# A change to a kernel

A Trainium2 kernel in raw Bass. Each change is traced through the code before it is run; then its result is given, and at the end why.

## The inputs

From the reference program:

~~~python
kernel_name = 'mk_recurrent_d2_jaxref_r8_8d0fa4'
~~~

The reference program's inputs, by name, type and shape:

~~~text
L0_attn_x: float32 [16, 256, 128]
L0_attn_Wq: float32 [128, 128]
L0_attn_Wk: float32 [128, 128]
L0_attn_Wv: float32 [128, 128]
L0_attn_Wf1: float32 [128, 16]
L0_attn_Wf2: float32 [16, 128]
L0_attn_Wbeta: float32 [128, 8]
L0_attn_Wog1: float32 [128, 16]
L0_attn_Wog2: float32 [16, 128]
L0_attn_norm_w: float32 [128]
L0_attn_Wo: float32 [128, 128]
L0_ffn_gate_w: float32 [64, 128]
L0_ffn_gate_bias: float32 [64]
L0_ffn_We_gate: float32 [64, 128, 64]
L0_ffn_We_up: float32 [64, 128, 64]
L0_ffn_We_down: float32 [64, 64, 128]
L0_ffn_Ws_gate: float32 [128, 64]
L0_ffn_Ws_up: float32 [128, 64]
L0_ffn_Ws_down: float32 [64, 128]
L1_attn_wq: float32 [128, 32]
L1_attn_bq: float32 [32]
L1_attn_wqc: float32 [32, 0]
L1_attn_bqc: float32 [0]
L1_attn_wqr: float32 [128, 128]
L1_attn_bqr: float32 [128]
L1_attn_wkv: float32 [128, 32]
L1_attn_bkv: float32 [32]
L1_attn_wkr: float32 [128, 128]
L1_attn_bkr: float32 [128]
L1_attn_wkc: float32 [32, 0]
L1_attn_bkc: float32 [0]
L1_attn_wv: float32 [32, 128]
L1_attn_bv: float32 [128]
L1_attn_wo: float32 [128, 128]
L1_attn_bo: float32 [128]
L1_ffn_gate: float32 [128, 16]
L1_ffn_W1: float32 [16, 128, 256]
L1_ffn_b1: float32 [16, 256]
L1_ffn_W2: float32 [16, 256, 128]
L1_ffn_b2: float32 [16, 128]
~~~

## The kernel

This version passes the check below. Parts that the changes do not touch are left out, as marked.

~~~python
from contextlib import ExitStack
import numpy as np
import concourse.bass as bass
from concourse import mybir
F32 = mybir.dt.float32
F32R = mybir.dt.float32r
BF16 = mybir.dt.bfloat16
ALU = mybir.AluOpType
ACT = mybir.ActivationFunctionType
AX = mybir.AxisListType
P = 128
B, N, D = 16, 256, 128
TP = 32
# ... lines 14 to 16 left out
BS = P // TP
LN_EPS = 1e-5
H0, HD0 = 8, 16
ZC = 5 * HD0 + 1
ZW = H0 * ZC
ZQ, ZK, ZV, ZF, ZG, ZB = 0, 16, 32, 48, 64, 80
# ... lines 23 to 31 left out
E1, F1, K1 = 16, 256, 3
class Count:
    def __init__(self, tile, per_tile):
        self.base, self.per_tile, self.n = tile * per_tile, per_tile, 0
    def next(self, k=1):
        self.n += k
        return self.base + self.n
    def check(self):
        assert self.n == self.per_tile, (self.n, self.per_tile)
def layer0(nc, d, scratch, sem):
    z_dram, y_dram, g_dram = scratch
    with ExitStack() as ctx:
# ... lines 44 to 91 left out
        zr = [sb(f"zr{i}", [P, TP, ZC]) for i in range(2)]
        am = sb("am", [P, TP, HD0])
        prod = sb("prod", [P, TP, HD0])
# ... lines 95 to 136 left out
        s_ev = sem("moe_slot_copied")
        s_h1 = sem("moe_product_ready")
        s_h = sem("moe_hidden_ready")
        s_dn = sem("moe_hidden_used")
        s_s0 = sem("state_zeroed")
        s_y_ps = sem("moe_out_in_psum")
        s_y = sem("moe_out_copied")
        s_g_ps = sem("moe_outT_in_psum")
        s_g = sem("gate_ready")
        s_gst = sem("gate_stored")
        s_sig = sem("z_sigmoid_done")
        s_silu = sem("z_silu_done")
        s_kk = sem("k_squares_summed")
        s_kn = sem("k_norm_ready")
        s_pr = sem("prep_chain")
        s_st = sem("recurrence_step")
        s_po = sem("post_chain")
        s_yy = sem("y_squares_summed")
        s_yn = sem("y_norm_ready")
# ... lines 156 to 162 stand in the diff
        CH = 16
        chunks = [(w, c) for c in range(E0 // CH) for w in (0, 1)] + [(2, 0)]
        block = ctx.enter_context(nc.Block())
        @block.sync
        def _(sp):
            xr = d["L0_attn_x"].rearrange("(s b) (t n) d -> t b n s d", b=BS, n=TP)
            def load_x(t):
                for b in range(BS):
                    src = xr[bass.ds(t, 1), b].rearrange("o n s d -> (o n) s d")
                    sp.dma_start(x_sb[TP * b:TP * (b + 1), :, :], src).then_inc(s_x, 16)
            load_x(0)
            sp.dma_start(ident[:, :], d["c_ident"]).then_inc(s_small, 16)
            sp.dma_start(onehot[:, :], d["c_onehot"]).then_inc(s_small, 16)
            sp.dma_start(tri[:, :], d["c_tri"].rearrange("(o c) -> o c", o=1).to_broadcast([P, G0 * G0])).then_inc(s_small, 16)
            sp.dma_start(bias64[:, :], d["L0_ffn_gate_bias"].rearrange("(o c) -> o c", o=1).to_broadcast([P, E0])).then_inc(s_small, 16)
            sp.dma_start(wf1[:, 0, :], d["L0_attn_Wf1"]).then_inc(s_small, 16)
            sp.dma_start(wf1[:, 1, :], d["L0_attn_Wog1"]).then_inc(s_small, 16)
            sp.dma_start(wf2[:, 0, :], d["L0_attn_Wf2"]).then_inc(s_small, 16)
            sp.dma_start(wf2[:, 1, :], d["L0_attn_Wog2"]).then_inc(s_small, 16)
# ... lines 182 to 186 left out
            for k, (w, c) in enumerate(chunks):
# ... lines 188 to 190 left out
                if w < 2:
                    src = d[names[w]][c * CH:(c + 1) * CH].rearrange("e i f -> i e f")
                    sp.dma_start(dst[:, 0:CH * F0].rearrange("p (e f) -> p e f", e=CH), src).then_inc(s_stage[k % 3], 16)
# ... lines 194 to 198 left out
            def pass_z(t, par):
# ... lines 200 to 205 left out
                sp.dma_start(zr[par][:, :, :], z_dram[bass.ds(t, 1)].rearrange("o s b h n c -> (o s b h) n c")).then_inc(s_zld, 16)
# ... lines 207 to 232 left out
        def _(pool):
            pool.memset(eps[:, 0:1], LN_EPS).then_inc(s_eps, 1)
            pool.memset(eps[:, 1:2], RNN_EPS).then_inc(s_eps, 1)
            for k, (w, c) in enumerate(chunks):
# ... lines 237 to 239 left out
                for m, (hi, lo, at, n, off) in enumerate(parts):
                    src = stages[k % 3][:, off:off + n]
                    pool.tensor_scalar(hi[:, at:at + n], src, 1.0, 1.0, ALU.mult, ALU.mult).then_inc(s_hi_tmp, 1)
                    pool.wait_ge(s_hi_tmp, k + 1 + m)
                    pool.tensor_tensor(lo[:, at:at + n], src, hi[:, at:at + n].bitcast(F32), ALU.subtract).then_inc(s_split, 1)
# ... lines 245 to 260 left out
        def _(act):
            act.wait_ge(s_eps, 2)
            act.wait_ge(s_small, SMALL * 16)
            act.activation(wp[:, :, ZB], wbeta[:, :], ACT.Copy).then_inc(s_w12, 1)
# ... lines 265 to 286 left out
            def recurrence_inputs(t, par):
                act.wait_ge(s_zld, t * 16 + 16)
                act.activation(zr[par][:, :, ZF:ZC], zr[par][:, :, ZF:ZC], ACT.Sigmoid).then_inc(s_sig, 1)
                act.activation(zr[par][:, :, ZQ:ZF], zr[par][:, :, ZQ:ZF], ACT.Silu).then_inc(s_silu, 1)
            def key_norm(t):
                act.wait_ge(s_kk, t + 1)
                act.activation(coef[:, 0, :], coef[:, 0, :], ACT.Sqrt, bias=eps[:, 1:2]).then_inc(s_kn, 1)
            def tile(t, par, ahead):
# ... lines 295 to 298 left out
                for r in range(SLOTS):
                    p, what = r // 3, r % 3
                    n = P if p < PAIRS else F0
                    if ahead and r == NORM_SLOT:
                        norm(t + 1)
                    if ahead and r == 3 * PROJECT_PAIR:
                        project(t + 1, 1 - par)
                    if ahead and r == INPUT_SLOT:
# ... lines 307 to 316 left out
                act.wait_ge(s_yy, t + 1)
                act.activation(coef[:, 5, :], coef[:, 5, :], ACT.Sqrt, bias=eps[:, 1:2], scale=1.0 / HD0).then_inc(s_yn, 1)
                if ahead:
# ... lines 320 to 330 left out
        def _(pe):
# ... lines 332 to 345 left out
            def project(t, par):
# ... lines 347 to 351 left out
                for s in range(NS):
                    if s >= 2:
                        pe.wait_ge(s_zc, t * NS + (s - 1))
                    xs = slice(P * s, P * (s + 1))
# ... lines 356 to 360 left out
                for s in range(NS):
                    xs = slice(P * s, P * (s + 1))
                    last = split3(pb[:, 0, E0 * s:E0 * (s + 1)], xt_hi[par][:, xs], xt_lo[par][:, xs], wr_hi[:, :], wr_lo[:, :], first=(s == 0))
                last.then_inc(s_lg, 1)
            def experts(t, par, ahead):
# ... lines 366 to 386 left out
                for p in range(PAIRS + 1):
                    if ahead and p == PROJECT_PAIR:
# ... lines 389 to 393 left out
                    for what, (w_hi, w_lo) in enumerate(((wg_hi, wg_lo), (wu_hi, wu_lo))):
                        r = 3 * p + what
                        slot_free(r)
                        if p < PAIRS:
                            at = slice(2 * F0 * p, 2 * F0 * (p + 1))
                            last = split3(pb[:, r % 4, :], w_hi[:, at], w_lo[:, at], xt_hi[par][:, :], xt_lo[par][:, :])
                        else:
                            at = slice(E0 * F0, (E0 + 1) * F0)
# ... lines 402 to 422 left out
        def _(dve):
# ... lines 424 to 433 left out
            dve.tensor_tensor(wp_lo[:, :], wpf, wp_hi[:, :].bitcast(F32), ALU.subtract).then_inc(s_wp, 1)
            dve.tensor_tensor(wr_lo[:, :], pb[:, 1, 0:E0], wr_hi[:, :].bitcast(F32), ALU.subtract).then_inc(s_wp, 1)
            dve.wait_ge(s_s0, 1)
            def layer_norm(t, par, stage):
                if stage == 0:
                    dve.wait_ge(s_x, (t + 1) * (16 * BS))
                    dve.tensor_reduce(stat[:, 0, :], x_sb[:, :, :], AX.X, ALU.add).then_inc(s_ln, 1)
# ... lines 441 to 443 left out
                    dve.tensor_tensor(xc[:, :, :], x_sb[:, :, :], over(stat[:, 1, :], D), ALU.add).then_inc(s_xc, 1)
                elif stage == 1:
                    dve.wait_ge(s_sq, t + 1)
                    dve.tensor_reduce(stat[:, 2, :], xn[:, :, :], AX.X, ALU.add).then_inc(s_var, 1)
                elif stage == 2:
# ... lines 449 to 452 left out
                else:
                    dve.wait_ge(s_xth, t + 1)
                    dve.tensor_tensor(xt_lo[par][:, :], pb[:, 0, :], xt_hi[par][:, :].bitcast(F32), ALU.subtract).then_inc(s_xtl, 1)
            def route(t):
                c = Count(t, ROUTE)
                dve.wait_ge(s_sc, t + 1)
                dve.tensor_tensor(biased[:, :, :], scores[:, :, :], bias64[:, :].unsqueeze(1).to_broadcast([P, NS, E0]), ALU.add).then_inc(s_rt, 1)
# ... lines 460 to 466 left out
                dve.tensor_tensor(group_score[:, :, :], tog[:, :, :, 0], tog[:, :, :, 1], ALU.add).then_inc(s_rt, 1)
# ... lines 468 to 476 left out
                dve.tensor_tensor(cmp_gt[:, :, :, :], cmp_gt[:, :, :, :], cmp_eq[:, :, :, :], ALU.add).then_inc(s_rt, 1)
                dve.wait_ge(s_rt, c.next())
                dve.tensor_reduce(penalty[:, :, :], cmp_gt[:, :, :, :], AX.X, ALU.add).then_inc(s_rt, 1)
# ... lines 480 to 483 left out
                dve.tensor_tensor(m4, biased[:, :, :].rearrange("p s (g e) -> p s g e", g=G0), over(penalty[:, :, :], EG0), ALU.add).then_inc(s_rt, 1)
# ... lines 485 to 491 left out
                    dve.match_replace(replaced[:, s, :], top8[:, s, :], masked[:, s, :], 2 * NEG).then_inc(s_rt, 1)
                dve.wait_ge(s_rt, c.next(NS))
                dve.tensor_tensor(replaced[:, :, :], replaced[:, :, :], masked[:, :, :], ALU.not_equal).then_inc(s_rt, 1)
                dve.wait_ge(s_rt, c.next())
                dve.tensor_tensor(cw[:, :, :], replaced[:, :, :], scores[:, :, :], ALU.mult).then_inc(s_rt, 1)
                dve.wait_ge(s_rt, c.next())
                dve.tensor_reduce(cw_sum[:, :], cw[:, :, :], AX.X, ALU.add).then_inc(s_rt, 1)
                dve.wait_ge(s_rt, c.next())
                dve.tensor_scalar(cw_sum[:, :], cw_sum[:, :], 1e-20, None, ALU.add).then_inc(s_rt, 1)
                dve.wait_ge(s_rt, c.next())
                dve.reciprocal(cw_sum[:, :], cw_sum[:, :]).then_inc(s_rt, 1)
                dve.wait_ge(s_rt, c.next())
                dve.tensor_scalar(cw_sum[:, :], cw_sum[:, :], ROUTE_SCALE, None, ALU.mult).then_inc(s_rt, 1)
                dve.wait_ge(s_rt, c.next())
                dve.tensor_tensor(cw[:, :, :], cw[:, :, :], over(cw_sum[:, :], E0), ALU.mult).then_inc(s_rt, 1)
                dve.wait_ge(s_rt, c.next())
                dve.tensor_copy(cws[:, :, 0:E0], cw[:, :, :]).then_inc(s_rt, 1)
                dve.wait_ge(s_rt, c.next())
                dve.tensor_tensor(cws[:, :, E0:2 * E0], cw[:, :, :], cws[:, :, 0:E0].bitcast(F32), ALU.subtract).then_inc(s_cws, 1)
                c.check()
# ... lines 512 to 529 stand in the diff
                dve.wait_ge(s_pr, c.next())
                dve.tensor_tensor(am[:, :, :], prod[:, :, :], over(neg_beta, HD0), ALU.mult).then_inc(s_pr, 1)
                dve.wait_ge(s_pr, c.next())
                for out, a, b in ((w1_to_r, am[:, :, :], k), (w1_to_o, am[:, :, :], q), (r_to_o, k, q)):
                    dve.tensor_tensor(prod[:, :, :], a, b, ALU.mult).then_inc(s_pr, 1)
                    dve.wait_ge(s_pr, c.next())
                    dve.tensor_reduce(out, prod[:, :, :], AX.X, ALU.add).then_inc(s_pr, 1)
                    dve.wait_ge(s_pr, c.next())
                dve.tensor_tensor(w1_to_r, w1_to_r, neg_beta, ALU.mult).then_inc(s_pr, 1)
                dve.wait_ge(s_pr, c.next())
                c.check()
            fs, ks, kfs, qfs = (ra[:, j] for j in range(4))
            state, part = rs[:, 0], rs[:, 1]
            def step(t, par, n):
                q, k, v, f, g = fields(par)
                at = t * (STEPS * TP) + STEPS * n
                row = lambda ap: ap[:, n:n + 1, :].to_broadcast([P, HD0, HD0])
                w1, w2, w3, r = (wh[:, n, j, :] for j in range(4))
                dve.wait_ge(s_st, at - 1 if n else at)
                dve.tensor_tensor(fs, row(f), state, ALU.mult).then_inc(s_st, 1)
# ... lines 550 to 553 left out
                dve.tensor_reduce(w1, ks, AX.X, ALU.add).then_inc(s_st, 1)
                dve.wait_ge(s_st, at + 3)
                dve.tensor_reduce(w2, kfs, AX.X, ALU.add).then_inc(s_st, 1)
                dve.wait_ge(s_st, at + 4)
                dve.scalar_tensor_tensor(out=r, in0=w1, scalar=w1_to_r[:, n:n + 1], in1=v[:, n, :],
                                         op0=ALU.mult, op1=ALU.add).then_inc(s_st, 1)
                dve.tensor_tensor(x1[:, :, :], row(am), over(w1, HD0), ALU.mult).then_inc(s_st, 1)
                dve.wait_ge(s_st, at + 6)
                dve.scalar_tensor_tensor(out=r, in0=w2, scalar=neg_beta[:, n:n + 1], in1=r,
                                         op0=ALU.mult, op1=ALU.add).then_inc(s_st, 1)
                dve.wait_ge(s_st, at + 7)
                dve.tensor_tensor(part, fs, x1[:, :, :], ALU.add).then_inc(s_st, 1)
# ... lines 566 to 568 left out
                dve.wait_ge(s_st, at + 10)
                dve.tensor_tensor(state, part, x2[:, :, :], ALU.add).then_inc(s_st, 1)
                dve.wait_ge(s_st, at + 11)
                dve.tensor_reduce(w3, qfs, AX.X, ALU.add).then_inc(s_st, 1)
            def finish(t, par):
                q, k, v, f, g = fields(par)
                c = Count(t, POST)
                w1, w3, r = (wh[:, :, j, :] for j in (0, 2, 3))
                dve.wait_ge(s_st, (t + 1) * (STEPS * TP))
                dve.tensor_tensor(prod[:, :, :], w1, over(w1_to_o, HD0), ALU.mult).then_inc(s_po, 1)
                dve.wait_ge(s_po, c.next())
                dve.wait_ge(s_yst, t * 16)
                dve.tensor_tensor(yo[:, :, :], prod[:, :, :], w3, ALU.add).then_inc(s_po, 1)
                dve.tensor_tensor(am[:, :, :], r, over(r_to_o, HD0), ALU.mult).then_inc(s_po, 1)
                dve.wait_ge(s_po, c.next(2))
                dve.tensor_tensor(yo[:, :, :], yo[:, :, :], am[:, :, :], ALU.add).then_inc(s_po, 1)
                dve.wait_ge(s_po, c.next())
                dve.tensor_tensor(yo[:, :, :], yo[:, :, :], g, ALU.mult).then_inc(s_po, 1)
                dve.wait_ge(s_po, c.next())
# ... lines 588 to 600 stand in the diff
                        layer_norm(t + 1, 1 - par, LN_AT.index(n))
# ... lines 602 to 610 stand in the diff
            tile(NT - 2, 0, True)
            tile(NT - 1, 1, False)
def layer1(nc, d, scratch, out_dram, sem):
    y_dram, g_dram, x2_dram, g1_dram = scratch
    with ExitStack() as ctx:
        def sb(name, shape, dt=F32):
            return ctx.enter_context(nc.sbuf_tensor("l1_" + name, shape, dt))
        NB = B + 1
        ident = sb("ident", [P, P])
        ident_b, mask_b = sb("ident_b", [P, P], BF16), sb("mask_b", [P, P], BF16)
        rot = sb("rot", [P, P])
        rows = sb("rows", [2 * E1 + 4, P])
        cols = sb("cols", [P, 2 * E1 + 4])
        rcols = sb("rcols", [P, 2])
        eps = sb("eps", [P, 2])
        carrier = sb("carrier", [P, 1])
        wo0 = sb("wo0", [P, D])
        wproj = sb("wproj", [P, 2, D])
        wqk = sb("wqk", [P, 2, 4, D], F32R)
# ... lines 630 to 640 left out
        big0 = sb("big0", [P, E1 * F1], F32R)
        big1 = sb("big1", [P, E1 * F1], F32R)
        big2 = sb("big2", [P, E1 * F1])
        w1_hi, w1_lo = big0, big1
# ... lines 645 to 647 left out
        ckvT = sb("ckvT", [P, B, N])
# ... lines 649 to 675 left out
        mT = [sb(f"mT{i}", [P, N], F32R) for i in range(2)]
        place = 0
        def carve(pattern, **sizes):
            nonlocal place
            n = int(np.prod(list(sizes.values())))
            place += n
            assert place <= E1 * F1
# ... lines 683 to 698 left out
        s_w1 = sem("m_w1_loaded")
        s_w1b = sem("m_w1_second_half_loaded")
        s_w2 = sem("m_w2_loaded")
        s_init = sem("m_constants_set")
# ... lines 703 to 705 left out
        s_w1s = sem("m_w1_split")
# ... lines 707 to 744 left out
        s_ua_act = sem("a_unit_read_by_act")
        s_ua_dve = sem("a_unit_read_by_dve")
        s_mc = sem("a_max_chain")
        s_mhl = sem("a_max_split")
        s_st = sem("a_scoresT_in_psum")
        s_pt = sem("a_probs_ready")
        s_pv = sem("a_probs_used")
        s_rec = sem("a_sums_inverted")
        s_raw = sem("a_raw_out_copied")
        s_tb = sem("a_raw_out_transposed")
        s_ot = sem("a_out_ready")
        s_oT_ps, s_oT = sem("a_outT_in_psum"), sem("a_outT_ready")
        s_wo = sem("a_wo_in_psum")
        s_fin = sem("a_final_chain")
        s_done = sem("a_out_final")
        s_ost = sem("a_out_stored")
        PE_AT = {1: "yT", 3: "mix", 9: "xT", 12: "router"}
        ACT_AT = {5: "yT", 12: "square", 15: "sqrt", 20: "xT", 30: "exp"}
        MIX_AT, CENTRE_AT = (3, 5, 6, 9), 13
# ... lines 764 to 775 stand in the diff
            return s_ua_dve, b * N_DVE + (i + 1 - sum(BY_ACT[:i + 1]))
        block = ctx.enter_context(nc.Block())
        @block.sync
        def _(sp):
            def w(dst, src):
                sp.dma_start(dst, src).then_inc(s_w, 16)
            row = lambda name: d[name].rearrange("(o c) -> o c", o=1)
            w(ident[:, :], d["c_ident"])
            w(rot[:, :], d["c_rot"])
            w(qmask[:, :], d["c_qmask"])
            w(rope[:, 1, 0:P], d["c_mask"])
            sp.wait_ge(s_init, 9)
            w(rows[0:2 * E1, :], d["L1_ffn_b1"].rearrange("e (a p) -> (e a) p", a=2))
            w(rows[2 * E1:2 * E1 + 1, :], row("L1_attn_bqr"))
            w(rows[2 * E1 + 1:2 * E1 + 2, :], row("L1_attn_bkr"))
            w(rows[2 * E1 + 2:2 * E1 + 3, :], row("L0_attn_norm_w"))
            w(rows[2 * E1 + 3:2 * E1 + 4, 0:DC1], row("L1_attn_bkv"))
            w(wo0[:, :], d["L0_attn_Wo"])
            w(wproj[:, 0, :], d["L1_attn_wqr"])
            w(wproj[:, 1, :], d["L1_attn_wkr"])
# ... lines 796 to 805 left out
            def load(t):
                for b in range(BS):
                    sp.dma_start(xs[TP * b:TP * (b + 1), :, :], xr[bass.ds(t, 1), b].rearrange("o n s d -> (o n) s d")).then_inc(s_x, 16)
                for s in range(NS):
                    for b in range(BS):
                        src = y_dram[bass.ds(t, 1), (s * BS + b) * H0:(s * BS + b + 1) * H0]
                        sp.dma_start(ys[TP * b:TP * (b + 1), s, :].rearrange("p (h c) -> p h c", h=H0),
                                     src.rearrange("o h n c -> (o n) h c")).then_inc(s_yld, 16)
                sp.dma_start(gs[:, :, :], g_dram[bass.ds(t, 1)].rearrange("o s p c -> (o p) s c")).then_inc(s_gld, 16)
            load(0)
            for half, ready in enumerate((s_w1, s_w1b)):
                at = slice(half * (E1 // 2), (half + 1) * (E1 // 2))
                sp.dma_start(ckvT[:, at, :], d["L1_ffn_W1"][at].rearrange("e i f -> i e f")).then_inc(ready, 16)
            for a in range(2):
                sp.dma_start(w2[:, :, a, :], d["L1_ffn_W2"].rearrange("e (a f) n -> a f e n", a=2)[a]).then_inc(s_w2, 16)
            def store_tile(dst, src, t, signal):
                r = dst.rearrange("(s b) (t n) d -> t b n s d", b=BS, n=TP)
                for b in range(BS):
                    sp.dma_start(r[bass.ds(t, 1), b].rearrange("o n s d -> (o n) s d"), src[TP * b:TP * (b + 1)]).then_inc(signal, 16)
# ... lines 825 to 866 left out
        def _(pool):
            zeroed = rows[:, :], wkv[:, :], b2[:, :], wv[:, :], bo[:, :], ones[:, :], gT[:, :]
            for i, (buffer, value) in enumerate((*((z, 0.0) for z in zeroed), (eps[:, 0:1], LN_EPS), (ones[0:1, :], 1.0))):
                if i:
                    pool.wait_ge(s_init, i)
                pool.memset(buffer, value).then_inc(s_init, 1)
            pool.wait_ge(s_init, 9)
            pool.wait_ge(s_w1s, 4)
            pool.memset(ckvT[DC1:DC1 + 1, :, :], 1.0).then_inc(s_init, 1)
            pool.wait_ge(s_init, 10)
            with pool.Fori(0, NT) as t:
                at = bass.ds(t * TP, TP)
                for j, (hi, lo) in enumerate(((qh, ql), (kh, kl))):
                    pool.wait_ge(s_qkh, t * 2 + (j + 1))
                    pool.tensor_tensor(lo[:, :, at], rope[:, 2 * j, :].rearrange("p (b n) -> p b n", n=TP), hi[:, :, at].bitcast(F32), ALU.subtract).then_inc(s_qkl, 1)
            pool.wait_ge(s_rep, 3)
            pool.memset(ckv_b, 0.0).then_inc(s_init, 1)
            for i in range(2):
                pool.wait_ge(s_init, 11 + 2 * i)
                pool.memset(vp[i], 0.0).then_inc(s_init, 1)
                pool.wait_ge(s_init, 12 + 2 * i)
                pool.memset(vp[i][:, :, :, HD1:HD1 + 1], 1.0).then_inc(s_init, 1)
        @block.scalar
        def _(act):
            act.wait_ge(s_w, NW * 16)
            act.wait_ge(s_cols_ps, 1)
            act.activation(cols[:, :], pb[:, 0, 0:2 * E1 + 4], ACT.Copy).then_inc(s_cols, 1)
# ... lines 894 to 900 stand in the diff
                    act.activation(yT[:, :], pb[:, 0, :], ACT.Copy, scale=cols[:, 2 * E1 + 2:2 * E1 + 3]).then_inc(s_yt, 1)
                elif stage == "square":
                    act.wait_ge(s_xc, t + 1)
                    act.activation(xn[:, :, :], xc[:, :, :], ACT.Square).then_inc(s_sq, 1)
                elif stage == "sqrt":
                    act.wait_ge(s_var, t + 1)
                    act.activation(stat[:, 3, :], stat[:, 2, :], ACT.Sqrt, bias=eps[:, 0:1], scale=1.0 / D).then_inc(s_std, 1)
                elif stage == "xT":
                    act.wait_ge(s_xt_ps, t + 1)
                    act.activation(xt[par][:, 0, :], pb[:, 0, :], ACT.Copy).then_inc(s_xth, 1)
                elif stage == "exp":
                    act.wait_ge(s_cen, t + 1)
                    act.activation(raw[:, :, :], logits[:, :, :], ACT.Exp).then_inc(s_exp, 1)
            def tile(t, par, ahead):
                act.wait_ge(s_kv_ps, t + 1)
                act.wait_ge(s_w1s, 4)
                at = bass.ds(t * TP, TP)
                act.activation(ckvT[0:DC1, :, at], pb[0:DC1, 0, :].rearrange("p (b n) -> p b n", n=TP), ACT.Gelu,
                               bias=cols[0:DC1, 2 * E1 + 3:2 * E1 + 4]).then_inc(s_kv, 1)
# ... lines 920 to 924 left out
                for r in range(2 * E1):
# ... lines 926 to 933 left out
                    if ahead and r in ACT_AT:
# ... lines 935 to 948 left out
            def a_unit(b, par, i):
                if i == 0:
                    act.activation(ckv_b[0:DC1 + 1, :], ckvT[0:DC1 + 1, bass.ds(b, 1), :].rearrange("p o n -> p (o n)"), ACT.Copy).then_inc(s_ckb, 1)
                if not BY_ACT[i]:
                    return
                src = pb[:, i % 2, :]
                act.wait_ge(s_ua, b * NU + (i + 1))
                if UNITS[i] == "k":
                    act.activation(kr[par][:, 512 * i:512 * (i + 1)], src, ACT.Copy).then_inc(s_ua_act, 1)
                elif UNITS[i] == "q_act":
                    for h in range(H1 // 2, H1):
                        g, j = h // 4 - 2, h % 4
                        last = act.activation(qb[par][:, h, :], src[:, N * g:N * (g + 1)], ACT.Copy, scale=qmask[:, j:j + 1])
                    last.then_inc(s_ua_act, 1)
                elif UNITS[i] == "v":
                    act.activation(vp[par][:, :, :, 0:HD1], src[:, 0:2 * D].rearrange("p (k h c) -> p k h c", k=2, h=H1),
                                   ACT.Copy).then_inc(s_ua_act, 1)
                else:
                    act.activation(mT[par][:, :], src[:, 0:N], ACT.Copy).then_inc(s_ua_act, 1)
            def x_unit(b, par, u):
                act.wait_ge(s_st, b * XU + (u + 1))
                act.wait_ge(s_pv, b * (XU // 2) + max(u // 2 - 1, 0))
                at = 512 * (2 + 2 * (u % 2)) + N
                act.activation(pt[:, u % 4, :], pbf[:, at:at + 3 * N], ACT.Exp, scale=float(1.0 / np.sqrt(HD1))).then_inc(s_pt, 1)
            def o_unit(b, i):
                if i == O_RAW:
                    act.wait_ge(s_pv, (b + 1) * (XU // 2))
                    act.activation(o_raw, pb[:, 6:8, :], ACT.Copy).then_inc(s_raw, 1)
                if i == O_WO:
                    act.wait_ge(s_oT_ps, b + 1)
                    act.activation(oT[:, :], pb[:, 6, 0:N], ACT.Copy).then_inc(s_oT, 1)
            def both(ba, bx, bo, pa, px, po):
                for i in range(NU):
# ... lines 982 to 985 left out
                    if bx is not None and i % 2 == 0 and i // 2 < XU:
                        x_unit(bx, px, i // 2)
            act.wait_ge(s_init, 15)
# ... lines 989 to 999 left out
        def _(pe):
# ... lines 1001 to 1011 left out
            pe.wait_ge(s_prep, PREP)
            sub = [slice(P * s, P * (s + 1)) for s in range(NS)]
            def front(t, par, stage):
# ... lines 1015 to 1021 left out
                elif stage == "mix":
# ... lines 1023 to 1027 left out
                elif stage == "xT":
# ... lines 1029 to 1038 left out
            def tile(t, par, ahead):
# ... lines 1040 to 1047 left out
                pe.wait_ge(s_w1s, 4)
                pe.wait_ge(s_w2, 32)
                for e in range(E1 + 1):
                    if ahead and e in PE_AT:
                        front(t + 1, 1 - par, PE_AT[e])
                    if e < E1:
                        for a in range(2):
# ... lines 1055 to 1057 left out
                            elif r == 2:
# ... lines 1059 to 1061 left out
                            at = slice(P * r, P * (r + 1))
                            split3(pb[:, 2 + r % 3, :], w1_hi[:, at], w1_lo[:, at], hi, lo).then_inc(s_w1o, 1)
# ... lines 1064 to 1066 left out
                            last = mm(pb[:, 7, sub[s]], gT[:, sub[s]], b2[:, :])
                        last.then_inc(s_b2, 1)
                    if e > 0:
                        x = e - 1
                        pe.wait_ge(s_hid, t * (2 * E1) + (2 * x + 2))
                        if x >= 2:
                            pe.wait_ge(s_acc, t * (NS * E1) + NS * (x - 1))
                        for s in range(NS):
                            for a in range(2):
                                last = mm(pb[:, 5 + x % 2, sub[s]], hid[:, (2 * x + a) % HR, sub[s]], w2[:, x, a, :],
                                          start=(a == 0), stop=(a == 1))
                        last.then_inc(s_w2o, 1)
            for stage in PE_AT.values():
                front(0, 0, stage)
            with pe.Fori(0, NT // 2 - 1) as i:
                tile(i * 2, 0, True)
                tile(i * 2 + 1, 1, True)
            tile(NT - 2, 0, True)
            tile(NT - 1, 1, False)
            def a_unit(b, par, i):
# ... lines 1087 to 1094 stand in the diff
                    hi, lo, kind = (kh, kl, 2) if u == "k" else (qh, ql, 0)
                    for g in range(2):
                        group = 2 * (i % 2) + g
                        out = bank[:, N * g:N * (g + 1)]
                        mm(out, rep[:, kind, group, :], hi[:, bass.ds(b, 1), :].rearrange("p o n -> p (o n)"), stop=False)
                        last = mm(out, rep[:, kind + 1, group, :], lo[:, bass.ds(b, 1), :].rearrange("p o n -> p (o n)"), start=False)
                elif u == "v":
                    pe.wait_ge(s_ckb, b + 1)
                    for k in range(2):
                        last = mm(bank[:, D * k:D * (k + 1)], ckv_b[:, P * k:P * (k + 1)], wv[:, :])
                elif u[0:3] == "max":
                    j, k = i - UNITS.index(u), int(u[3])
                    pe.wait_ge(*read(b, 3))
                    for m in range(2):
                        h, out = 2 * j + m, bank[:, N * m:N * (m + 1)]
                        mm(out, qb[par][:, h, P * k:P * (k + 1)], kr[par][:, N * (h // 4):N * (h // 4 + 1)], stop=False)
                        last = mm(out[:, P * k:P * (k + 1)], ident_b[:, :], mask_b[:, :], start=False)
                else:
                    pe.wait_ge(s_mhl, b + 1)
# ... lines 1114 to 1116 left out
            def scores_t(b, par, u):
                if u == 0:
                    pe.wait_ge(s_ua_act, (b + 1) * N_ACT)
                    pe.wait_ge(s_pt, b * XU)
                elif u >= 2:
                    pe.wait_ge(s_pt, b * XU + (u - 1))
                bank = 512 * (2 + 2 * (u % 2))
                for k, m, lo in ((1, 1, N), (1, 0, P), (0, 0, 2 * N), (0, 1, 3 * N)):
# ... lines 1125 to 1128 left out
                    mm(out, esel[:, h, :], mT[par][:, :], start=False, stop=False)
                    last = mm(out[:, P * k:P * (k + 1)], mask_b[:, :], ident_b[:, :], start=False)
                last.then_inc(s_st, 1)
            def values(b, par, u):
                pe.wait_ge(s_pt, b * XU + (u + 2))
                if u == 0:
                    pe.wait_ge(s_done, b)
                out = pb[:, 6 + u // 4, N * (u // 2 % 2):N * (u // 2 % 2 + 1)]
                for k in range(2):
                    for m in range(4):
                        p = pt[:, (u + m // 2) % 4, :]
                        p = p[:, P * (m % 2):P * (m % 2 + 1)] if k else p[:, N * (1 + m % 2):N * (2 + m % 2)]
                        last = pe.matmul(out[VC * m:VC * (m + 1), P * k:N], vp[par][:, k, 2 * u + m, :], p, start=(k == 0), stop=(k == 1),
                                         skip_group_check=True, tile_position=(0, VC * m))
                last.then_inc(s_pv, 1)
            def o_unit(b, i):
                if i == O_TB:
                    pe.wait_ge(s_raw, b + 1)
                    for g in range(4):
                        for k in range(2):
                            src = o_raw[:, g // 2, N * (g % 2) + P * k:N * (g % 2) + P * (k + 1)]
                            last = pe.transpose(pb[:, 6 + k, P * g:P * (g + 1)], src, ident[:, :])
                    last.then_inc(s_tb, 1)
                if i == O_OT:
                    pe.wait_ge(s_ot, b + 1)
                    for k in range(2):
                        last = pe.transpose(pb[:, 6, P * k:P * (k + 1)], o_tok[:, k, :], ident[:, :])
                    last.then_inc(s_oT_ps, 1)
                if i == O_WO:
                    pe.wait_ge(s_oT, b + 1)
                    for k in range(2):
                        out = pb[:, 7, D * k:D * (k + 1)]
                        mm(out, oT[:, P * k:P * (k + 1)], wo[:, :], stop=False)
                        last = mm(out, ones[:, :], bo[:, :], start=False)
                    last.then_inc(s_wo, 1)
            def both(ba, bx, bo_, pa, px, po):
                for i in range(NU):
                    if bx is not None and i % 2 == 0:
# ... lines 1167 to 1174 stand in the diff
                        a_unit(ba, pa, i)
            pe.wait_ge(s_rep, 3)
            pe.wait_ge(s_qkl, NT * 2)
            both(0, None, None, 0, None, None)
            both(1, 0, None, 1, 0, None)
            with pe.Fori(0, B // 2 - 1) as i:
                both(i * 2 + 2, i * 2 + 1, i * 2, 0, 1, 0)
                both(i * 2 + 3, i * 2 + 2, i * 2 + 1, 1, 0, 1)
            both(None, B - 1, B - 2, None, 1, 0)
            both(None, None, B - 1, None, None, 1)
        @block.vector
        def _(dve):
            def over(ap, n):
                return ap.unsqueeze(len(ap.shape)).to_broadcast([*ap.shape, n])
            half = D // 2
            dve.wait_ge(s_w, NW * 16)
            dve.wait_ge(s_init, 9)
            for j in range(2):
                w, hi = wproj[:, j, :], wqk_hi[:, 2 * j, :]
                dve.tensor_copy(hi, w).then_inc(s_prep, 1)
                dve.tensor_scalar(wqk_hi[:, 2 * j + 1, 0:half], w[:, half:D], -1.0, None, ALU.mult).then_inc(s_prep, 1)
                dve.tensor_copy(wqk_hi[:, 2 * j + 1, half:D], w[:, 0:half]).then_inc(s_prep, 1)
                dve.wait_ge(s_prep, 6 * j + 3)
                whole = hi.bitcast(F32)
                dve.tensor_tensor(wqk_lo[:, 2 * j, :], w, whole, ALU.subtract).then_inc(s_prep, 1)
                dve.tensor_tensor(wqk_lo[:, 2 * j + 1, 0:half], whole[:, half:D], w[:, half:D], ALU.subtract).then_inc(s_prep, 1)
                dve.tensor_tensor(wqk_lo[:, 2 * j + 1, half:D], w[:, 0:half], whole[:, 0:half], ALU.subtract).then_inc(s_prep, 1)
            dve.tensor_copy(wkv_hi[:, :], wkv[:, :]).then_inc(s_prep, 1)
            dve.tensor_copy(gate_hi[:, :], gate[:, :]).then_inc(s_prep, 1)
            dve.tensor_copy(ident_b[:, :], ident[:, :]).then_inc(s_prep, 1)
            dve.tensor_copy(mask_b[:, :], rope[:, 1, 0:P]).then_inc(s_prep, 1)
# ... lines 1206 to 1219 stand in the diff
                    dve.wait_ge(s_gld, t * 16 + 16)
                    dve.wait_ge(s_x, (t + 1) * (16 * BS))
                    dve.wait_ge(s_s_ps, t + 1)
                    dve.tensor_tensor(xc[:, :, :], pb[:, 1, :].rearrange("p (s c) -> p s c", s=NS), gs[:, :, :], ALU.mult).then_inc(s_ln, 1)
                    dve.wait_ge(s_ln, t * LN + 1)
                    dve.tensor_tensor(xs[:, :, :], xs[:, :, :], xc[:, :, :], ALU.add).then_inc(s_x2, 1)
                    dve.wait_ge(s_x2, t + 1)
                    dve.tensor_reduce(stat[:, 0, :], xs[:, :, :], AX.X, ALU.add).then_inc(s_ln, 1)
                    dve.wait_ge(s_ln, t * LN + 2)
                    dve.tensor_scalar(stat[:, 1, :], stat[:, 0, :], -1.0 / D, None, ALU.mult).then_inc(s_ln, 1)
                    dve.wait_ge(s_ln, t * LN + 3)
                    dve.tensor_tensor(xc[:, :, :], xs[:, :, :], over(stat[:, 1, :], D), ALU.add).then_inc(s_xc, 1)
                elif stage == 1:
                    dve.wait_ge(s_sq, t + 1)
                    dve.tensor_reduce(stat[:, 2, :], xn[:, :, :], AX.X, ALU.add).then_inc(s_var, 1)
                elif stage == 2:
                    dve.wait_ge(s_std, t + 1)
                    dve.reciprocal(stat[:, 4, :], stat[:, 3, :]).then_inc(s_ln, 1)
                    dve.wait_ge(s_ln, t * LN + 4)
                    dve.tensor_tensor(xn[:, :, :], xc[:, :, :], over(stat[:, 4, :], D), ALU.mult).then_inc(s_xn, 1)
                else:
                    dve.wait_ge(s_xth, t + 1)
                    dve.tensor_tensor(xt[par][:, 1, :], pb[:, 0, :], xt[par][:, 0, :].bitcast(F32), ALU.subtract).then_inc(s_xtl, 1)
            def turn(t):
                dve.wait_ge(s_qkl, t * 2)
                at = bass.ds(t * TP, TP)
                for j in range(2):
                    for m, (bias, table) in enumerate(((cols[:, 2 * E1 + j:2 * E1 + j + 1], cosT), (rcols[:, j:j + 1], sinT))):
# ... lines 1248 to 1251 left out
                        dve.scalar_tensor_tensor(out=dst, in0=pb[:, 2 + 2 * j + m, :].rearrange("p (b n) -> p b n", n=TP), scalar=bias,
                                                 in1=table[:, at].unsqueeze(1).to_broadcast([P, B, TP]),
                                                 op0=ALU.add, op1=ALU.mult).then_inc(s_rope, 1)
                    dve.wait_ge(s_rope, t * ROPE + 2 * (j + 1))
                    dve.tensor_tensor(rope[:, 2 * j, :], rope[:, 2 * j, :], rope[:, 1, :], ALU.add).then_inc(s_rope_done, 1)
            peak, total = row1[:, 0, :], row1[:, 1, :]
            def centre(t):
                lg = pb[:, 1, 0:NS * E1].rearrange("p (s e) -> p s e", s=NS)
                dve.wait_ge(s_lg, t + 1)
                dve.tensor_reduce(peak, lg, AX.X, ALU.max).then_inc(s_peak, 1)
                dve.wait_ge(s_peak, t + 1)
                dve.tensor_tensor(logits[:, :, :], lg, over(peak, E1), ALU.subtract).then_inc(s_cen, 1)
            def route(t, par):
                c = Count(t, ROUTE)
                dve.wait_ge(s_exp, t + 1)
                dve.tensor_reduce(total, raw[:, :, :], AX.X, ALU.add).then_inc(s_rt, 1)
# ... lines 1268 to 1287 left out
                dve.tensor_reduce(total, raw[:, :, :], AX.X, ALU.add).then_inc(s_rt, 1)
# ... lines 1289 to 1294 left out
                c.check()
            def experts(t, par, ahead):
                dve.wait_ge(s_gt, t + 1)
                dve.wait_ge(s_acc0, t + 1)
                for e in range(E1):
                    if ahead and e in MIX_AT:
                        mix(t + 1, 1 - par, MIX_AT.index(e))
                    if ahead and e == CENTRE_AT:
                        centre(t + 1)
                    dve.wait_ge(s_w2o, t * E1 + (e + 1))
                    for s in range(NS):
                        sub = slice(P * s, P * (s + 1))
                        if e:
                            dve.wait_ge(s_acc, t * (NS * E1) + (NS * (e - 1) + s + 1))
                        dve.scalar_tensor_tensor(out=acc[:, s, :], in0=pb[:, 5 + e % 2, sub], scalar=gtok[par][:, s, e:e + 1],
                                                 in1=acc[:, s, :], op0=ALU.mult, op1=ALU.add).then_inc(s_acc, 1)
            def tile(t, par, ahead):
                turn(t)
                experts(t, par, ahead)
                if ahead:
                    route(t + 1, 1 - par)
            for stage in range(4):
# ... lines 1317 to 1322 stand in the diff
            tile(NT - 2, 0, True)
            tile(NT - 1, 1, False)
            dve.wait_ge(s_rep_ld, 16)
            dve.tensor_copy(rep[:, :, :, :].rearrange("p k g r -> p (k g r)"), rep_stage).then_inc(s_rep, 1)
            dve.wait_ge(s_rep_ld, 32)
            dve.memset(mhl[:, :, :].bitcast(F32), 0.0).then_inc(s_rep, 1)
            dve.tensor_copy(esel[:, :, :], rep_stage.rearrange("p (h m) -> p h m", h=H1)).then_inc(s_rep, 1)
            def a_unit(b, par, i):
                if BY_ACT[i]:
                    return
                src, u = pb[:, i % 2, :], UNITS[i]
                dve.wait_ge(s_ua, b * NU + (i + 1))
                if u == "q_dve":
                    for g in range(2):
                        q = src[:, N * g:N * (g + 1)].unsqueeze(1).to_broadcast([P, 4, N])
                        last = dve.tensor_tensor(qb[par][:, 4 * g:4 * (g + 1), :], q, over(qmask[:, :], N), ALU.mult)
                    last.then_inc(s_ua_dve, 1)
                    return
# ... lines 1341 to 1347 stand in the diff
                    dve.tensor_tensor(mhl[:, :, H1:2 * H1], mrow[:, :, :], mhl[:, :, 0:H1].bitcast(F32), ALU.subtract).then_inc(s_mhl, 1)
            def o_unit(b, par, n, i):
                if i == O_NORM:
                    raw_o = pb[:, 6:8, :].rearrange("p k (h c) -> p k h c", h=H1)
                    dve.wait_ge(s_tb, b + 1)
                    dve.reciprocal(rec[:, :, :], raw_o[:, :, :, HD1]).then_inc(s_rec, 1)
                    dve.wait_ge(s_rec, b + 1)
                    o = o_tok.rearrange("p k (h c) -> p k h c", h=H1)
                    for k in range(2):
                        last = dve.tensor_tensor(o[:, k], raw_o[:, k, :, 0:HD1], over(rec[:, k, :], HD1), ALU.mult)
                    last.then_inc(s_ot, 1)
                if i == O_END:
                    dve.wait_ge(s_wo, b + 1)
                    dve.wait_ge(s_g1l[par], n * 16 + 16)
                    dve.tensor_tensor(prodb, pb[:, 7, 0:N].rearrange("p (k c) -> p k c", k=2), g1b[par], ALU.mult).then_inc(s_fin, 1)
                    dve.wait_ge(s_fin, b + 1)
                    dve.wait_ge(s_x2l[par], n * 16 + 16)
                    dve.wait_ge(s_ost, b * 16)
                    dve.tensor_tensor(outb, prodb, x2b[par], ALU.add).then_inc(s_done, 1)
            def both(ba, bo, pa, po, n):
                for i in range(NU):
# ... lines 1369 to 1392 left out
def constants():
# ... lines 1394 to 1408 left out
    for kind, parts in enumerate(((0, 1), (2,), (0, 2), (1,))):
# ... lines 1410 to 1435 left out
~~~

## The check

Each version is built for the chip and then run in the instruction-level simulator with its race detector on. The run must end, and the outputs must be finite and agree with the reference within bounds. A version can fail by a data race, a semaphore race, a deadlock, NaN or inf, wrong values, a read of memory that it has not written, or a refusal by the build. The simulator fills memory that was never written with NaN and refuses most reads of bytes that still belong to an earlier tile.

## Change 1, to the kernel above

~~~diff
--- before.py
+++ after.py
@@ -156,7 +156,7 @@
         s_yo = sem("y_ready")
         s_yst = sem("y_stored")
         LN, PREP, POST, ROUTE = 3, 13, 7, 57
-        LN_AT, ROUTE_AT = (3, 6, 7, 10), 17
+        LN_AT, ROUTE_AT = (3, 6, 7, 12), 20
         PROJECT_PAIR, NORM_SLOT, INPUT_SLOT = 15, 24, 66
         SMALL = 13
         stages = [r[:, 0:2, :].rearrange("p a b -> p (a b)") for r in (act_g, act_u, act_c)]
@@ -512,18 +512,21 @@
             def fields(par):
                 return (zr[par][:, :, a:a + HD0] for a in (ZQ, ZK, ZV, ZF, ZG))
             knorm, neg_beta, w1_to_r, w1_to_o, r_to_o, ynorm = (coef[:, i, :] for i in range(6))
+            def prepare_norm(t, par):
+                q, k, v, f, g = fields(par)
+                dve.wait_ge(s_silu, t + 1)
+                dve.tensor_tensor(prod[:, :, :], k, k, ALU.mult).then_inc(s_pr, 1)
+                dve.wait_ge(s_pr, t * PREP + 1)
+                dve.tensor_reduce(knorm, prod[:, :, :], AX.X, ALU.add).then_inc(s_kk, 1)
+                dve.wait_ge(s_sig, t + 1)
+                dve.tensor_scalar(neg_beta, zr[par][:, :, ZB], -2.0, None, ALU.mult).then_inc(s_pr, 1)
             def prepare(t, par):
                 q, k, v, f, g = fields(par)
                 c = Count(t, PREP)
-                dve.wait_ge(s_silu, t + 1)
-                dve.tensor_tensor(prod[:, :, :], k, k, ALU.mult).then_inc(s_pr, 1)
-                dve.wait_ge(s_pr, c.next())
-                dve.tensor_reduce(knorm, prod[:, :, :], AX.X, ALU.add).then_inc(s_kk, 1)
-                dve.wait_ge(s_sig, t + 1)
-                dve.tensor_scalar(neg_beta, zr[par][:, :, ZB], -2.0, None, ALU.mult).then_inc(s_pr, 1)
+                c.next(2)
                 dve.wait_ge(s_kn, t + 1)
                 dve.reciprocal(knorm, knorm).then_inc(s_pr, 1)
-                dve.wait_ge(s_pr, c.next(2))
+                dve.wait_ge(s_pr, c.next())
                 dve.tensor_tensor(k, k, over(knorm, HD0), ALU.mult).then_inc(s_pr, 1)
                 dve.wait_ge(s_pr, c.next())
                 dve.tensor_tensor(prod[:, :, :], f, k, ALU.mult).then_inc(s_pr, 1)
@@ -588,13 +591,12 @@
                 dve.tensor_tensor(prod[:, :, :], yo[:, :, :], yo[:, :, :], ALU.mult).then_inc(s_po, 1)
                 dve.wait_ge(s_po, c.next())
                 dve.tensor_reduce(ynorm, prod[:, :, :], AX.X, ALU.add).then_inc(s_yy, 1)
+            def finish_norm(t):
                 dve.wait_ge(s_yn, t + 1)
                 dve.reciprocal(ynorm, ynorm).then_inc(s_po, 1)
-                dve.wait_ge(s_po, c.next())
+                dve.wait_ge(s_po, (t + 1) * POST)
                 dve.tensor_tensor(yo[:, :, :], yo[:, :, :], over(ynorm, HD0), ALU.mult).then_inc(s_yo, 1)
-                c.check()
             def tile(t, par, ahead):
-                prepare(t, par)
                 for n in range(TP):
                     step(t, par, n)
                     if ahead and n in LN_AT:
@@ -602,9 +604,17 @@
                     if ahead and n == ROUTE_AT:
                         route(t + 1)
                 finish(t, par)
+                if ahead:
+                    dve.wait_ge(s_yy, t + 1)
+                    prepare_norm(t + 1, 1 - par)
+                finish_norm(t)
+                if ahead:
+                    prepare(t + 1, 1 - par)
             for stage in range(4):
                 layer_norm(0, 0, stage)
             route(0)
+            prepare_norm(0, 0)
+            prepare(0, 0)
             with dve.Fori(0, NT // 2 - 1) as i:
                 tile(i * 2, 0, True)
                 tile(i * 2 + 1, 1, True)
@@ -764,12 +774,12 @@
         NW = 21
         LN, ROPE, ROUTE = 4, 4, NS + 10
         PREP = 18
-        UNITS = ["k"] * 2 + ["q_dve", "q_act", "v"] + ["max0"] * 8 + ["max1"] * 8 + ["mT"]
+        UNITS = ["k"] * 2 + ["q_dve", "q_act"] + ["max0"] * 8 + ["max1"] * 8 + ["v", "mT"]
         NU = len(UNITS)
         BY_ACT = [u in ("k", "q_act", "v", "mT") for u in UNITS]
         N_ACT, N_DVE = sum(BY_ACT), NU - sum(BY_ACT)
         XU = H1 // 2
-        O_RAW, O_TB, O_NORM, O_OT, O_WO, O_END = 0, 1, 2, 3, 4, 5
+        O_RAW, O_TB, O_NORM, O_OT, O_WO, O_END = 0, 1, 3, 5, 6, 7
         def read(b, i):
             if BY_ACT[i]:
                 return s_ua_act, b * N_ACT + sum(BY_ACT[:i + 1])
@@ -894,7 +904,7 @@
             act.wait_ge(s_cols_ps, 2)
             act.activation(rcols[:, :], pb[:, 1, 0:2], ACT.Copy).then_inc(s_cols, 1)
             act.wait_ge(s_cols, 2)
-            act.wait_ge(s_init, 10)
+            act.wait_ge(s_init, 9)
             def front(t, par, stage):
                 if stage == "yT":
                     act.wait_ge(s_yt_ps, t + 1)
@@ -1087,8 +1097,6 @@
                 u, bank = UNITS[i], pb[:, i % 2, :]
                 if i >= 2:
                     pe.wait_ge(*read(b, i - 2))
-                elif i == 0:
-                    pe.wait_ge(s_ua_dve, b * N_DVE)
                 else:
                     pe.wait_ge(s_ua_act, b * N_ACT)
                 if u == "k" or u[0] == "q":
@@ -1167,8 +1175,8 @@
                         u = i // 2
                         if u < XU:
                             scores_t(bx, px, u)
-                        if u % 2 == 1 and 0 <= u - 3 < XU:
-                            values(bx, px, u - 3)
+                        if u % 2 == 0 and 0 <= u - 4 < XU:
+                            values(bx, px, u - 4)
                     if bo_ is not None:
                         o_unit(bo_, i)
                     if ba is not None:
@@ -1206,14 +1214,6 @@
             dve.wait_ge(s_prep, 16)
             dve.tensor_tensor(wkv_lo[:, :], wkv[:, :], wkv_hi[:, :].bitcast(F32), ALU.subtract).then_inc(s_prep, 1)
             dve.tensor_tensor(gate_lo[:, :], gate[:, :], gate_hi[:, :].bitcast(F32), ALU.subtract).then_inc(s_prep, 1)
-            for i, ready in enumerate((s_w1, s_w1b)):
-                dve.wait_ge(ready, 16)
-                n = E1 * F1 // 2
-                src = ckvT[:, i * (E1 // 2):(i + 1) * (E1 // 2), :].rearrange("p e f -> p (e f)")
-                at = slice(n * i, n * (i + 1))
-                dve.tensor_copy(w1_hi[:, at], src).then_inc(s_w1s, 1)
-                dve.wait_ge(s_w1s, 2 * i + 1)
-                dve.tensor_tensor(w1_lo[:, at], src, w1_hi[:, at].bitcast(F32), ALU.subtract).then_inc(s_w1s, 1)
             dve.wait_ge(s_cols, 2)
             def mix(t, par, stage):
                 if stage == 0:
@@ -1317,6 +1317,14 @@
                 mix(0, 0, stage)
             centre(0)
             route(0, 0)
+            for i, ready in enumerate((s_w1, s_w1b)):
+                dve.wait_ge(ready, 16)
+                n = E1 * F1 // 2
+                src = ckvT[:, i * (E1 // 2):(i + 1) * (E1 // 2), :].rearrange("p e f -> p (e f)")
+                at = slice(n * i, n * (i + 1))
+                dve.tensor_copy(w1_hi[:, at], src).then_inc(s_w1s, 1)
+                dve.wait_ge(s_w1s, 2 * i + 1)
+                dve.tensor_tensor(w1_lo[:, at], src, w1_hi[:, at].bitcast(F32), ALU.subtract).then_inc(s_w1s, 1)
             with dve.Fori(0, NT // 2 - 1) as i:
                 tile(i * 2, 0, True)
                 tile(i * 2 + 1, 1, True)
@@ -1341,7 +1349,7 @@
                 j, k = i - UNITS.index(u), int(u[3])
                 src = src.rearrange("p (h n) -> p h n", h=2)[:, :, 0:P * (k + 1)]
                 dve.tensor_reduce(mrow[:, k, 2 * j:2 * j + 2], src, AX.X, ALU.max).then_inc(s_ua_dve, 1)
-                if i == NU - 2:
+                if i == NU - 3:
                     dve.wait_ge(s_ua_dve, (b + 1) * N_DVE)
                     dve.tensor_copy(mhl[:, :, 0:H1], mrow[:, :, :]).then_inc(s_mc, 1)
                     dve.wait_ge(s_mc, b + 1)
~~~

### Trace

**Step 1. Hunks in order.**
- `LN_AT`, `ROUTE_AT`: layer 0 steps at which DVE runs `layer_norm` stage 3 and `route`.
- `prepare` is split: `prepare_norm` takes the first two `s_pr` increments, `s_kk`, `prod`, `coef` rows 0 and 1.
- `finish` is split: `finish_norm` holds `s_yn`, the last `s_po`, `yo`, `coef` row 5.
- `tile` prepares tile t+1 at its end; the prologue prepares tile 0.
- `UNITS`: "v" moves from 4 to 20; `O_*` become 0, 1, 3, 5, 6, 7.
- ACT waits `s_init` 9 instead of 10.
- PE units 0 and 1 both wait on `s_ua_act`.
- `values` moves to even u with u-4.
- The W1 split (`s_w1s`, `big0`, `big1`, `ckvT`) moves after `route(0, 0)`.
- `NU - 2` becomes `NU - 3`.

**Step 2. LN_AT and ROUTE_AT.** DVE now gives `s_xtl` for t+1 at step 12 and enters `route` at 20. Order 3, 6, 7, 12, 20 is kept, so the projection that `route` awaits through `s_sc` can have its `s_xtl` first. `LN_AT.index(n)` still gives 0 to 3. Steps in between wait only on `s_st`, DVE's own. No new wait exists; only time moves.

**Step 3. Counts of s_pr and s_po.** In `prepare_norm(t)`: increment 1, wait `t * PREP + 1`, then `neg_beta` is increment 2. In `prepare`: `c.next(2)` gives n = 2, the reciprocal is increment 3, and `wait_ge(s_pr, c.next())` waits base+3. Formerly 1 then 2, also 3. The total stays 13 and `c.check()` holds. The wait of 3 also covers `neg_beta` before `am` reads it.
`finish`: waits 1, 3, 4, 5, 6, then the reciprocal in `finish_norm` is the seventh, waited as `(t + 1) * POST`. For t = 0 that is 7; for t = 1, 14. The next `finish` starts at base 7. All increments come from DVE in order.

**Step 4. Is any buffer overwritten by preparing t+1 before finish_norm(t)?**
- `prod`: last read by the `ynorm` reduce with `s_yy`; `dve.wait_ge(s_yy, t + 1)` precedes `prepare_norm`.
- `neg_beta`, `w1_to_r`: read by steps of t; `finish` waits `s_st` to `(t + 1) * (STEPS * TP)`.
- `w1_to_o`, `r_to_o`, `am`: read in `finish` under `s_po` 1, 3 and 4, each waited.
- `knorm`: its previous read was waited in `prepare(t)`.
- `ynorm` is row 5 and ACT's Sqrt on it runs beside writes of rows 0 and 1, disjoint columns.
- `zr[1 - par]`: `k` is rewritten after `s_silu` t+1 and `s_sig` t+1, and `finish(t)` reads `zr[par]`.

`step(t+1, 0)` reads `am` and `k` after the last `s_pr` wait, 13 of its tile. `yo` is not touched by the preparation.

**Step 5. Can the new order stall against ACT?** DVE signals `s_yy` and then, after `s_silu`, `s_kk`, both ahead of its waits on `s_yn` and `s_kn`. ACT runs the `s_yy` wait and Sqrt, then an `if ahead:` part that is left out. If `key_norm(t + 1)` stands there or at the next tile's start, its `s_kk` is already given. The remaining question is whether `s_silu` of t+1 could depend on `s_yo` of t, which now comes later. The body at `INPUT_SLOT` and the SP loop are left out; the slot's name places the inputs before ACT's `s_yy` wait, and no printed line ties `zr[1 - par]` to `finish_norm(t)`. That remains unseen, with nothing pointing to a cycle.
Parity: after the Fori, tile NT-3 has prepared NT-2 into `zr[0]`; `tile(NT - 2, 0, True)` prepares NT-1 into `zr[1]`. The prologue order equals the old one for t = 0.

**Step 6. New UNITS.** k 0,1; q_dve 2; q_act 3; max0 4–11; max1 12–19; v 20; mT 21. NU = 22, N_ACT = 5, N_DVE = 17.
Unit 4 (bank 0) waits `read(b, 2)`, `s_ua_dve` b*17+1, so `q_dve` is complete before the first max; `read(b, 3)` is `s_ua_act` b*5+3, both k and q_act. Unit 5 waits unit 3. Unit 20 waits `read(b, 18)`, DVE 16. Unit 21 waits DVE 17.
Unit 0 of b+1 reuses bank 0, last read by v on ACT; unit 1 reuses bank 1, last read by mT on ACT. Both wait `s_ua_act` (b+1)*5. The removed DVE wait guarded a max at 20, which is now v.
DVE's split of the maxima runs at i == 19, the last max, waiting 17. Were it 20, DVE would return early by `BY_ACT`; 19 is right.

**Step 7. Late v and its buffers.** `ckv_b` is rewritten by ACT at i = 0 of b+1; ACT already waited `s_ua` for units 20 and 21 of b, so the matmul read is done. `vp[par]` is written for b after PE's v(b), which follows `values(b-2)` in PE program order; the Trainium skill's TensorE page states that matmuls complete in program order. `values(b)` follows `scores_t(b, …, 0)`, which waits `s_ua_act` (b+1)*5, v and mT included.

**Step 8. values and pt slots.** `H1` is 16 by `g, j = h // 4 - 2`, XU = 8. values 0, 2, 4, 6 run at i = 8, 12, 16, 20, all below 22. `x_unit(4)` needs `s_pv` 1 (i = 8); `scores_t(6)` at i = 12 needs `s_pt` 5, which is exp 4, met. `scores_t(7)` at 14 needs exp 5, which needs `s_pv` 1. exp 6 needs `s_pv` 2, from i = 12. `values(6)` needs `s_pt` 8, from exp 7 with `s_st` 8 at i = 14. No cycle. ACT's v at 20 comes after `x_unit(7)` at 14.

**Step 9. The output chain in banks 6 and 7.** ACT copies at 0 after `s_pv` (b+1)*4; PE transposes at 1 after `s_raw`; DVE normalises at 3 after `s_tb`; PE writes bank 6 at 5 after `s_ot`; ACT copies and PE writes bank 7 at 6 after `s_oT`; DVE ends at 7 with `s_done`. `values(bx, 0)` at i = 8 waits `s_done` bx, which is the older batch's end. The PSUM page asks for guards per bank and quadrant between engines; each hand-over here has a semaphore. At i = 6 ACT's order in the left-out lines does not matter, since `scores_t(3)` precedes PE's `o_unit`.

**Step 10. The W1 move.** DVE now needs ACT's `front(0)` before giving `s_w1s`. Pool gives `s_init` 10 only after `s_w1s` 4. An ACT wait on 10 would close a loop; it is now 9, which still covers `eps`. ACT's first `ckvT` write is behind its own `act.wait_ge(s_w1s, 4)`, and PE's w1 reads behind the same wait in `tile`. Pool's row `DC1` and ACT's `0:DC1` are disjoint partitions; `a_unit` reads row `DC1` after `s_init` 15. Could PE's prologue need `s_w1s`? It only runs `front` stages after `s_prep` 18; the printed wait stands in `tile`. `centre(0)` needs `s_lg` and `route` needs `s_exp`, both from fronts. Inside the split, waits 1 and 3 are as before.
Aliases of `big0` and `big1` in left-out lines are not visible; nothing printed writes them before the loop.

**Step 11. Weighing.** No fault follows from the printed lines. The riskiest new access is `prepare(t + 1)` overwriting `am`, `prod` and `coef` before tile t is fully finished; the `s_po` waits and `dve.wait_ge(s_yy, t + 1)` close it. The next is the moved W1 split, closed by `act.wait_ge(s_init, 9)`. What is left is a possible stall in unseen SP or ACT lines. The forecast is a pass.

Verdict before the run: it passes the check (chance of passing: 87 in 100).

### Result

The version passed the check.

## Why change 1 passed

A near version deadlocked:

~~~text
DeadlockException: Deadlock detected!
simulate(): machine quiescent with 18 timeline(s) still parked — deadlock:
  core 0 I-10057: parked on SemWait { wait: SyncWait { sync_type: semaphore, id: 172, ant_name: Some("m_x2_ready"), wait_mode: sem_ge_imm, wait_value: Some(1), wait_reg: None }, receive_overhead_ns: 0 }
  core 0 I-10333: parked on SemWait { wait: SyncWait { sync_type: semaphore, id: 164, ant_name: Some("m_w1_split"), wait_mode: sem_ge_imm, wait_value: Some(4), wait_reg: None }, receive_overhead_ns: 35 }
[cut]
~~~

From that version to this one:

~~~diff
--- before.py
+++ after.py
@@ -157,5 +157,5 @@
         s_yst = sem("y_stored")
         LN, PREP, POST, ROUTE = 3, 13, 7, 57
-        LN_AT, ROUTE_AT = (3, 6, 7, 10), 17
+        LN_AT, ROUTE_AT = (3, 6, 7, 12), 20
         PROJECT_PAIR, NORM_SLOT, INPUT_SLOT = 15, 24, 66
         SMALL = 13
@@ -905,5 +905,5 @@
             act.activation(rcols[:, :], pb[:, 1, 0:2], ACT.Copy).then_inc(s_cols, 1)
             act.wait_ge(s_cols, 2)
-            act.wait_ge(s_init, 10)
+            act.wait_ge(s_init, 9)
             def front(t, par, stage):
                 if stage == "yT":
~~~

The easiest place to break is the moved W1 split. DVE now increments `s_w1s` only after `mix(0, 0, stage)`, `centre(0)` and `route(0, 0)`. Those wait on `s_sq`, `s_std` and `s_exp`, which ACT's `front` gives. Pool gives its tenth `s_init` only after `pool.wait_ge(s_w1s, 4)`.

With `act.wait_ge(s_init, 10)` ahead of `front`, ACT waits for Pool, Pool for DVE, and DVE for ACT. `act.wait_ge(s_init, 9)` breaks that cycle. Nine increments still cover the `eps` memset that `front` reads. ACT's first printed `ckvT` write keeps its own `act.wait_ge(s_w1s, 4)`, and PE's `tile` has the same wait.

The near version differs here only in the 10. Its message shows waits on `m_w1_split` for 4 and on `m_x2_ready` for 1. The first is likely Pool's wait. The second fits too: `s_x2` comes from mix stage 0, behind `dve.wait_ge(s_s_ps, t + 1)`, which likely needs ACT's yT stage; the message names no engine, and PE's lines there are left out. The other difference, `LN_AT`/`ROUTE_AT`, concerns layer 0 and neither semaphore.

The rule, that a cycle of semaphore waits never ends, comes from the code and the message. The chip was not run.

The trace in hindsight. The forecast was right. Step 10 decided it: "An ACT wait on 10 would close a loop; it is now 9", which is the cycle the near version met. Recounted: PREP 13 and POST 7; 22 units, 5 on ACT and 17 on DVE; `read(b, 19)` gives 17; `values` runs at i = 8, 12, 16, 20. Step 11 ranked `prepare(t + 1)` above the W1 move, while the near run's evidence concerns the W1 move. Step 5 rested on left-out SP and ACT lines, and step 10 on unseen aliases of `big0` and `big1` and unseen PE prologue lines; the pass settles those doubts in the simulator only.

To carry over. When work that increments a semaphore moves behind a prologue, follow every wait on it, including waits that reach the prologue's own engines through a third engine's count, as `s_init` 10 did here.
